# A change to a kernel

A Trainium2 kernel in raw Bass. Each change is traced through the code before it is run; then its result is given, and at the end why.

## The inputs

From the reference program:

~~~python
kernel_name = 'mk_conv_seq_d2_conv_nchw512_r2_c64233'
~~~

The reference program's inputs, by name, type and shape:

~~~text
x: float32 [8, 256, 48, 48]
L0_conv_Wk: float32 [256, 256]
L0_conv_bk: float32 [256]
L0_conv_Wq: float32 [256, 256]
L0_conv_bq: float32 [256]
L0_conv_Wv: float32 [256, 256]
L0_conv_bv: float32 [256]
L0_conv_Wp: float32 [256, 256]
L0_conv_bp: float32 [256]
L1_conv_w_qkv: float32 [768, 256]
L1_conv_w_dw: float32 [768, 1, 5, 5]
L1_conv_w_pw: float32 [96, 8, 8]
L1_conv_w_proj: float32 [256, 512]
L1_conv_bn_gamma: float32 [256]
L1_conv_bn_beta: float32 [256]
~~~

## The kernel

This version passes the check below. Parts that the changes do not touch are left out, as marked.

~~~python
from contextlib import ExitStack
import concourse.bass as bass
from concourse import mybir
from concourse.alu_op_type import AluOpType as ALU
ACT = mybir.ActivationFunctionType
F32 = mybir.dt.float32
F32R = mybir.dt.float32r
AX = mybir.AxisListType
P = 128
NIMG, C, H, W = 8, 256, 48, 48
HW = H * W
CT = C // P
CHUNK = 8 * W
NCH = HW // CHUNK
HEADS0, HD0 = 8, 32
PAIR = 2 * P
NPAIR = HW // PAIR
DIM, SCALE5, PAD = 8, 5, 2
HP, WP = H + 2 * PAD, W + 2 * PAD
NU = 6
PARTS = (1, 2, 1, 2, 0, 0)
HALVES = (0, 0, 1, 1, 0, 1)
EPS_ATT, EPS_BN = 1e-15, 1e-5
DY_PE = 3
NSH = 4
HALF = H // 2
RROWS = HALF + DY_PE - 1
DVE_TAPS = [(dy, dx) for dy in range(SCALE5) for dx in range(SCALE5) if not (dy < DY_PE and dx < NSH)]
NT = len(DVE_TAPS)
DG, AG = 10, HW // (2 * P)
DFIRST = PAD * WP - (DG * 2 * P - H * WP) // 2
assert DFIRST >= 0 and DFIRST + DG * 2 * P <= HP * WP and DFIRST + DG * 2 * P >= (PAD + H) * WP
PRODUCTS = ((0, 0, 0), (0, 1, 0), (2, 0, 1), (2, 1, 1))
SEG = (0, DG, DG + AG, 2 * DG + AG)
NTR = 2 * (DG + AG)
def slot_of(product):
    _, source, half = PRODUCTS[product]
    return 2 * source + half
def wait_count(eng, sem, value):
    if isinstance(value, int) and value <= 0:
        return
    eng.wait_ge(sem, value)
def settle(eng, value):
    return value if isinstance(value, int) else eng.snap(value)
def image_of(array, i):
    return array[i] if isinstance(i, int) else array[bass.ds(i, 1)].rearrange("o p c t -> p (o c) t")
def phase_l0(nc, dram, sem):
    with ExitStack() as ctx:
        def sb(name, shape, dtype=F32):
            return ctx.enter_context(nc.sbuf_tensor(name, shape, dtype))
        def ps(name, shape):
            return ctx.enter_context(nc.psum_tensor(name, shape, F32))
# ... lines 53 to 82 left out
        def ebank(n):
            return ep[:, n % 2, :].rearrange("p (t c) -> p t c", t=2)
# ... lines 85 to 92 left out
        NW = 6
        NE = 2 * NPAIR
        NK = CT * NCH
        PIECES = 4
        PIECE = HW // PIECES
        def piece(array, par, s):
            return array[:, par, :, s * PIECE:(s + 1) * PIECE]
        def split_input(eng, par, it):
            eng.wait_ge(x_in[1 - par], (it + 1 + par) * 16)
            return 1 - par
        block = ctx.enter_context(nc.Block())
        @block.sync
        def _(sp):
            for par in range(2):
                sp.dma_start(xs[:, par], dram["x"][par]).then_inc(x_in[par], 16)
                if par == 0:
                    for dst, name in ((wkqv, "wkqv"), (wp, "wp"), (bqv, "bqv"), (bkp, "bkp"),
                                      (ident, "ident"), (mask32, "mask32")):
                        sp.dma_start(dst[:], dram[name]).then_inc(w_in, 16)
            with sp.Fori(0, NIMG // 2 - 1) as it:
                for par in range(2):
                    written = sp.snap((2 * it + par + 1) * NPAIR)
                    stored = sp.snap((it + 1) * 16)
                    here = sp.snap(2 * it + par)
                    there = sp.snap(2 * it + par + 2)
                    sp.wait_ge(x1_done, written)
                    sp.dma_start(image_of(dram["x1"], here),
                                 xs[:, par]).then_inc(x_out[par], 16)
                    sp.wait_ge(x_out[par], stored)
                    sp.dma_start(xs[:, par], image_of(dram["x"], there)).then_inc(x_in[par], 16)
            for par in range(2):
                n = NIMG - 2 + par
                sp.wait_ge(x1_done, (n + 1) * NPAIR)
                sp.dma_start(dram["x1"][n], xs[:, par]).then_inc(x_out[par], 16)
            for par in range(2):
                sp.wait_ge(x_out[par], 16 * NIMG // 2)
# ... lines 129 to 133 left out
            def product3(out, left, right, start, stop):
                (lhi, llo), (rhi, rlo) = left, right
                nc.tensor.matmul(out, lhi, rhi, start=start, stop=False, skip_group_check=True)
                nc.tensor.matmul(out, lhi, rlo, start=False, stop=False, skip_group_check=True)
                return nc.tensor.matmul(out, llo, rhi, start=False, stop=stop, skip_group_check=True)
            def image(n, par):
                def x_part(kc, first, size):
                    return tuple(x[:, par, kc, first:first + size] for x in (xhi, xlo))
                def w_part(kc, first, size):
                    return tuple(w[:, kc, first:first + size] for w in (whi, wlo))
# ... lines 144 to 240 left out
        def _(act):
            act.wait_ge(w_in, 16 * NW)
            nc.scalar.copy(whi[:], wkqv[:]).then_inc(w_hi, 1)
            def high(par, s):
                nc.scalar.copy(piece(xhi, par, s), piece(xs, par, s)).then_inc(hi_ready, 1)
            act.wait_ge(x_in[0], 16)
            for s in range(PIECES):
                high(0, s)
            def image(n, par, it, nxt):
                def exponentials(g):
                    act.wait_ge(e_filled, n * NE + g + 1)
                    wait_count(act, ctx_step, n * NPAIR + g - 1)
                    nc.scalar.copy(ekT[:, g % 2], ebank(g)).then_inc(e_freed, 1)
                def exp_q(g):
                    act.wait_ge(q_shifted, n * NPAIR + g + 1)
                    nc.scalar.activation(qs[:, g], qs[:, g], ACT.Exp).then_inc(q_exp, 1)
                wait_count(act, e_filled, n * NE)
                for g in range(NK):
                    m, c = g // NCH, g % NCH
                    act.wait_ge(k_filled, n * NK + g + 1)
                    nc.scalar.activation(keys[:, m, c * CHUNK:(c + 1) * CHUNK], kx[:, (g + 1) % 2, :CHUNK],
                                         ACT.Identity, bias=bkp[:, 0, m:m + 1]).then_inc(k_freed, 1)
                wait_count(act, rk_ready, n)
                for m in range(CT):
                    act.wait_ge(nmax_ready, n * CT + m + 1)
                    nc.scalar.activation(keys[:, m, :], keys[:, m, :], ACT.Exp, bias=nmax[:, m:m + 1],
                                         accum_out=ksum[:, m:m + 1]).then_inc(exp_done, 1)
                for g in range(NPAIR):
                    if g >= 2:
                        exponentials(g - 2)
                    exp_q(g)
                    if nxt and 5 <= g < 5 + PIECES:
                        if g == 5:
                            wait_count(act, qv_filled, n * NPAIR)
                        high(split_input(act, par, it), g - 5)
                for g in range(NPAIR - 2, NPAIR):
                    exponentials(g)
                act.wait_ge(m_filled, n + 1)
                act.wait_ge(rk_ready, n + 1)
                wait_count(act, mtlo_ready, n)
                wait_count(act, x_filled, n * NPAIR)
                for h in range(CT):
                    last = nc.scalar.activation(mt[:, h], kx[:, 1, h * C:(h + 1) * C], ACT.Copy, scale=rk[:, h:h + 1])
                last.then_inc(mt_ready, 1)
                act.wait_ge(mt_ready, n + 1)
                nc.scalar.copy(mthi[:], mt[:]).then_inc(mthi_ready, 1)
                for g in range(NPAIR):
                    act.wait_ge(e_filled, n * NE + NPAIR + g + 1)
                    wait_count(act, x_filled, n * NPAIR + (g - 1 if g >= 2 else 0))
                    nc.scalar.copy(qnhi[:, g % 2], ebank(NPAIR + g)).then_inc(e_freed, 1)
            for par in range(2):
                image(par, par, 0, True)
            with act.Fori(1, NIMG // 2 - 1) as it:
                for par in range(2):
                    image(2 * it + par, par, it, True)
            for par in range(2):
                image(NIMG - 2 + par, par, NIMG // 2 - 1, par == 0)
        @block.gpsimd
        def _(pool):
            def image(n):
                for g in range(NPAIR):
                    pool.wait_ge(q_recip, n * NPAIR + g + 1)
                    qh = qs[:, g].rearrange("p t h d -> p (t h) d")
                    nc.gpsimd.tensor_tensor(qh, qh, qrc[:, g % 2].rearrange("p (h o) -> p h o", o=1).to_broadcast(
                        [P, 2 * HEADS0, HD0]), ALU.mult).then_inc(q_ready, 1)
            image(0)
            with pool.Fori(1, NIMG) as n:
                image(n)
        @block.vector
        def _(dve):
# ... lines 311 to 313 left out
            def low(n, par, s):
                dve.wait_ge(hi_ready, n * PIECES + s + 1)
                nc.vector.tensor_tensor(piece(xlo, par, s), piece(xs, par, s), piece(xhi, par, s).bitcast(F32),
                                        ALU.subtract).then_inc(lo_ready, 1)
            for s in range(PIECES):
                low(0, 0, s)
            def image(n, par, nxt):
                def values(g):
                    dve.wait_ge(qv_filled, n * NPAIR + g + 1)
# ... lines 323 to 345 left out
                def low_q(g):
                    dve.wait_ge(e_freed, n * NE + NPAIR + g + 1)
                    wait_count(dve, x_filled, n * NPAIR + (g - 1 if g >= 2 else 0))
                    nc.vector.tensor_tensor(qnlo[:, g % 2], ebank(NPAIR + g), qnhi[:, g % 2].bitcast(F32),
                                            ALU.subtract).then_inc(qnlo_ready, 1)
# ... lines 351 to 359 left out
                for m in range(CT):
                    dve.wait_ge(k_freed, n * NK + (m + 1) * NCH)
                    nc.vector.tensor_reduce(nmax[:, m:m + 1], keys[:, m, :], AX.X, ALU.max,
                                            negate=True).then_inc(nmax_ready, 1)
                for g in range(NPAIR):
                    values(g)
# ... lines 366 to 392 left out
def phase_l1(nc, dram, sem, bnst):
    with ExitStack() as ctx:
        def sb(name, shape, dtype=F32):
            return ctx.enter_context(nc.sbuf_tensor(name, shape, dtype))
        def ps(name, shape):
            return ctx.enter_context(nc.psum_tensor(name, shape, F32))
# ... lines 399 to 430 left out
        (w_in, x_in, zeroed, ones_set, w4_ready, pj_filled, pj_freed, rep_in0, rep_in1, tap_done,
         cv_filled, cv_freed, tr_filled, tr_freed, vk_step, vk_freed,
         vkm_ready, dsel_ready, sa_filled, sa_freed, sb_filled, sb_freed, den_filled, den_freed, r_ready,
         bc_filled, bc_freed, rhi_ready, rlo_ready, spread_ready, y_filled, y_freed, bn_done, y_out) = (
            sem(f"l1_{n}") for n in (
                "w_in x_in zeroed ones_set w4_ready pj_filled pj_freed rep_in0 rep_in1 tap_done "
                "cv_filled cv_freed tr_filled tr_freed vk_step vk_freed "
                "vkm_ready dsel_ready sa_filled sa_freed sb_filled sb_freed den_filled den_freed r_ready "
                "bc_filled bc_freed rhi_ready rlo_ready spread_ready y_filled y_freed bn_done y_out").split())
        rep_in = (rep_in0, rep_in1)
        NW = 10
        NDEN = NCH // 2
        BETWEEN = ((0, 1), (2, 3), (4,), (5,), (6,), (7,), (8, 9))
        def padded(b):
            return qpad[:, b, 0:HP * WP].rearrange("p (r c) -> p r c", r=HP)
        def bc_bank(j):
            return (pj if j < 2 else cv)[:, j % 2]
        def y_bank(k):
            return (tr if k % 4 < 2 else cv)[:, k % 2]
        def unit_at(i, u):
            return (i, u) if u < NU else (i + 1, u - NU)
        block = ctx.enter_context(nc.Block())
        @block.sync
        def _(sp):
            sp.dma_start(x1[:], dram["x1"][0]).then_inc(x_in, 16)
            for dst, name in ((wqkv, "wqkv"), (wproj, "wproj"), (pwbd, "pwbd"), (dws, "dws"), (pw4, "pw4"),
                              (dw4, "dw4"), (ident, "ident"), (mask8, "mask8"), (headsel, "headsel"),
                              (acc[:, 0, 0:8 * P].rearrange("p (c j h) -> p c j h", c=2, j=4), "spread")):
                sp.dma_start(dst if name == "spread" else dst[:], dram[name]).then_inc(w_in, 16)
            def image(i, nxt):
                for u in range(NU):
                    v_proj = settle(sp, i * (NU * NCH) + (u + 1) * NCH)
                    v_half = [settle(sp, (NU * i + u - 1) * NCH + 3 * (h + 1))
                              for h in range(2)]
                    if u == 3:
                        v_y = settle(sp, 2 * NCH * i)
                        at = settle(sp, i - 1)
                        if not isinstance(i, int) or i > 0:
                            sp.wait_ge(y_freed, v_y)
                            store_y(at)
                    if u == NU - 1 and nxt:
                        v_x = settle(sp, i * (NU * NCH) + NU * NCH)
                        at = settle(sp, i + 1)
                        sp.wait_ge(pj_filled, v_x)
                        sp.dma_start(x1[:], image_of(dram["x1"], at)).then_inc(x_in, 16)
                    sp.wait_ge(pj_freed, v_proj)
                    for h in range(2):
                        wait_count(sp, cv_filled, v_half[h])
                        for b in range(4):
                            for s in range(NSH):
                                first = h * HALF * WP + s
                                sp.dma_start(rep[32 * s:32 * s + 32, h, b, :],
                                             qpad[32 * b:32 * b + 32, u % 2, first:first + RROWS * WP]
                                             ).then_inc(rep_in[h], 16)
            def store_y(at):
                sp.dma_start(image_of(dram["y"], at), q[:, 0:2, :]).then_inc(y_out, 16)
            image(0, True)
            with sp.Fori(1, NIMG - 1) as i:
                image(i, True)
            image(NIMG - 1, False)
            sp.wait_ge(y_freed, 2 * NCH * NIMG)
            store_y(NIMG - 1)
            sp.wait_ge(y_out, 16 * NIMG)
        @block.tensor
        def _(pe):
            pe.wait_ge(w_in, 16 * NW)
            pe.wait_ge(w4_ready, 1)
            pe.wait_ge(spread_ready, 1)
            def project(i, u):
                if u == 0:
                    pe.wait_ge(x_in, 16 * i + 16)
                for c in range(NCH):
                    g = i * (NU * NCH) + u * NCH + c
                    wait_count(pe, pj_freed, g - 1)
                    if u == 2 and c == 0:
                        wait_count(pe, bc_freed, 4 * NCH * i)
                    for kc in range(CT):
                        mm = nc.tensor.matmul(pj[:, c % 2, :CHUNK], wqkv[:, kc, u, :],
                                              x1[:, kc, c * CHUNK:(c + 1) * CHUNK],
                                              start=(kc == 0), stop=(kc == CT - 1))
                    mm.then_inc(pj_filled, 1)
            def convolve(i, u):
                for c in range(NCH):
                    half, row = c // (NCH // 2), 8 * (c % (NCH // 2))
                    if c % (NCH // 2) == 0:
                        pe.wait_ge(rep_in[half], (i * NU + u + 1) * (16 * 16))
                    wait_count(pe, cv_freed, i * (NU * NCH) + u * NCH + c - 1)
                    if u == 0 and c == 0:
                        wait_count(pe, bc_freed, 4 * NCH * i)
                    if u == 1 and c == 0:
                        wait_count(pe, y_freed, 2 * NCH * i)
                    if c == 0:
                        pe.wait_ge(tap_done, (i * NU + u + 1) * NT)
                    for b in range(4):
                        taps = rep[:, half, b, :].rearrange("p (r c) -> p r c", c=WP)
                        for dy in range(DY_PE):
                            nc.tensor.matmul(cv[32 * b:32 * b + 32, c % 2, :CHUNK], w4[:, 4 * u + b, dy, :],
                                             taps[:, row + dy:row + dy + 8, 0:W],
                                             start=(dy == 0), stop=False, skip_group_check=True)
                    mm = nc.tensor.matmul(cv[:, c % 2, :CHUNK], pwbd[:, u, :], acc[:, u % 2, c * CHUNK:(c + 1) * CHUNK],
                                          start=False, stop=True, skip_group_check=True)
                    mm.then_inc(cv_filled, 1)
            def product(i, p, groups):
                u, source, half = PRODUCTS[p]
                last = (DG if source == 0 else AG) - 1
                base = i * NTR + SEG[p]
                def step(g):
                    pe.wait_ge(tr_freed, base + g + 1)
                    if g == 0:
                        wait_count(pe, vk_freed, i * 4 + p)
                        pe.wait_ge(ones_set, 1)
                    for t in range(2):
                        mm = nc.tensor.matmul(vk[:, 0:P + 1], kT[:, g % 2, t, :], vT[:, g % 2, t, :],
                                              start=(g == 0 and t == 0), stop=(g == last and t == 1))
                    mm.then_inc(vk_step, 1)
                for g in groups:
                    if g == 0 and source == 0:
                        pe.wait_ge(pj_freed, i * (NU * NCH) + (u + 2) * NCH)
                    if g == 0 and source == 1:
                        pe.wait_ge(cv_freed, i * (NU * NCH) + (u + 2) * NCH)
                    wait_count(pe, tr_freed, base + (g - 1 if g >= 2 else 0))
                    if g == 0 and p:
                        wait_count(pe, y_freed, 2 * NCH * i)
                    for t in range(2):
                        for kv in range(2):
                            if source == 0:
                                first = DFIRST + (2 * g + t) * P
                                src = qpad[:, kv, first:first + P]
                            else:
                                src = kva[:, kv, (2 * g + t) * P:(2 * g + t + 1) * P]
                            mm = nc.tensor.transpose(tr[:, g % 2, (2 * kv + t) * P:(2 * kv + t + 1) * P], src, ident[:])
                    mm.then_inc(tr_filled, 1)
                    if g >= 1:
                        step(g - 1)
                    if g == last:
                        step(g)
            def turn_product(i, p):
                pe.wait_ge(vkm_ready, 4 * i + p + 1)
                wait_count(pe, sb_freed, 4 * i + p)
                nc.tensor.transpose(ao[:, 0:P], vkm[:, p % 2, :], ident[:]).then_inc(sa_filled, 1)
            def project_product(i, p):
                pe.wait_ge(sa_freed, 4 * i + p + 1)
                nc.tensor.matmul(ao[:, P:P + C], vkmT[:, p % 2, :], wproj[:, slot_of(p), :],
                                 start=True, stop=True, skip_group_check=True).then_inc(sb_filled, 1)
            def denominators(i, d):
                if d == 0:
                    pe.wait_ge(sb_freed, 4 * i + 4)
                    pe.wait_ge(dsel_ready, 4 * i + 4)
                    pe.wait_ge(cv_freed, (i + 1) * NU * NCH)
                else:
                    pe.wait_ge(den_freed, i * NDEN + d)
                for j in range(4):
                    for e in range(2):
                        c = 2 * d + e
                        mm = nc.tensor.matmul(ao[32 * j:32 * j + 32, 0:CHUNK], dsel[:, j, e, :],
                                              q[:, j, c * CHUNK:(c + 1) * CHUNK], start=(e == 0), stop=(e == 1),
                                              skip_group_check=True)
                mm.then_inc(den_filled, 1)
            def attend(i, between):
                denominators(i, 0)
                if between:
                    product(i + 1, 0, BETWEEN[0])
                for c in range(NCH):
                    d = c // 2
                    if c % 2 == 0 and d + 1 < NDEN:
                        denominators(i, d + 1)
                    if c % 2 == 0:
                        pe.wait_ge(rhi_ready, i * NDEN + d + 1)
                        pe.wait_ge(rlo_ready, i * NDEN + d + 1)
                    for j in range(4):
                        if c >= 1:
                            pe.wait_ge(bc_freed, 4 * NCH * i + 4 * c + j - 3)
                        elif j == 0 and between:
                            pe.wait_ge(pj_freed, (i + 1) * (NU * NCH) + 2 * NCH)
                        nc.tensor.matmul(bc_bank(j)[:, :CHUNK], spread[:, c % 2, j, :], rhi[:, d % 2, :],
                                         start=True, stop=False)
                        nc.tensor.matmul(bc_bank(j)[:, :CHUNK], spread[:, c % 2, j, :], rlo[:, d % 2, :],
                                         start=False, stop=True).then_inc(bc_filled, 1)
                    if between:
                        product(i + 1, 0, BETWEEN[c + 1])
            def output(i, between):
                pe.wait_ge(bc_freed, 4 * NCH * (i + 1))
                if between:
                    pe.wait_ge(tr_freed, (i + 1) * NTR + DG)
                    pe.wait_ge(cv_freed, (i + 1) * (NU * NCH) + NCH)
                for c in range(NCH):
                    for m in range(CT):
                        k = 2 * c + m
                        if c >= 2:
                            pe.wait_ge(y_freed, 2 * NCH * i + k - 3)
                        for j in range(4):
                            mm = nc.tensor.matmul(y_bank(k)[:, :CHUNK], mt[:, j, m * P:(m + 1) * P],
                                                  q[:, j, c * CHUNK:(c + 1) * CHUNK], start=(j == 0), stop=(j == 3))
                        mm.then_inc(y_filled, 1)
            def image(i, prev, nxt):
                for u in range(NU):
                    if u == 0:
                        if prev:
                            attend(i - 1, True)
                        else:
                            product(i, 0, range(DG))
                    if u == 2:
                        product(i, 2, range(DG))
                    if u == 3:
                        turn_product(i, 2)
                    if u == 2:
                        turn_product(i, 1)
                    convolve(i, u)
                    if u + 2 < NU or nxt:
                        project(*unit_at(i, u + 2))
                    if u == 0 and prev:
                        output(i - 1, True)
                    if u == 0:
                        turn_product(i, 0)
                        project_product(i, 0)
                    if u == 1:
                        product(i, 1, range(AG))
                    if u == 2:
                        project_product(i, 1)
                    if u == 3:
                        project_product(i, 2)
                        product(i, 3, range(AG))
                    if u == 4:
                        turn_product(i, 3)
                    if u == 5:
                        project_product(i, 3)
            project(0, 0)
            project(0, 1)
            image(0, False, True)
            with pe.Fori(1, NIMG - 1) as i:
                image(i, True, True)
            image(NIMG - 1, True, False)
            attend(NIMG - 1, False)
            output(NIMG - 1, False)
        @block.scalar
        def _(act):
            act.wait_ge(w_in, 16 * NW)
            nc.scalar.copy(spread[:], acc[:, 0, 0:8 * P].rearrange("p (c j h) -> p c j h", c=2, j=4)
                           ).then_inc(spread_ready, 1)
            act.wait_ge(zeroed, 1)
            def project(i, u):
                if not (isinstance(i, int) and i == 0 and u < 2):
                    act.wait_ge(tap_done, (i * NU + u - 1) * NT)
                    for h in range(2):
                        act.wait_ge(rep_in[h], (i * NU + u - 1) * 256)
                    if u in (0, 1):
                        act.wait_ge(tr_filled, i * NTR)
                    if u in (2, 3):
                        act.wait_ge(tr_filled, i * NTR + DG)
                    if u in (4, 5):
                        act.wait_ge(tr_filled, i * NTR + SEG[3])
                        if not (isinstance(i, int) and i == 0):
                            act.wait_ge(y_filled, 2 * NCH * i)
                        wait_count(act, bn_done, 2 * NCH * i)
                        wait_count(act, y_out, 16 * i)
                for c in range(NCH):
                    act.wait_ge(pj_filled, i * (NU * NCH) + u * NCH + c + 1)
                    src = pj[:, c % 2, :CHUNK]
                    if PARTS[u] == 0:
                        nc.scalar.activation(q[:, HALVES[u], c * CHUNK:(c + 1) * CHUNK], src, ACT.Relu)
                    dst = padded(u % 2)[:, PAD + 8 * c:PAD + 8 * c + 8, PAD:PAD + W]
                    nc.scalar.copy(dst, src.rearrange("p (r c) -> p r c", c=W)).then_inc(pj_freed, 1)
            def convolve(i, u):
                if u < 4:
                    wait_count(act, tr_filled, i * NTR + (SEG[2] if u >= 2 else 0))
                elif not (isinstance(i, int) and i == 0):
                    act.wait_ge(y_filled, 2 * NCH * i)
                for c in range(NCH):
                    act.wait_ge(cv_filled, i * (NU * NCH) + u * NCH + c + 1)
                    span = slice(c * CHUNK, (c + 1) * CHUNK)
                    if PARTS[u] == 0:
                        dst = q[:, 2 + HALVES[u], span]
                    else:
                        dst = kva[:, PARTS[u] - 1, span]
                    nc.scalar.activation(dst, cv[:, c % 2, :CHUNK], ACT.Copy if PARTS[u] == 2 else ACT.Relu
                                         ).then_inc(cv_freed, 1)
            def product(i, p, groups):
                _, source, _ = PRODUCTS[p]
                last = (DG if source == 0 else AG) - 1
                base = i * NTR + SEG[p]
                for g in groups:
                    act.wait_ge(tr_filled, base + g + 1)
                    wait_count(act, vk_step, base + (g - 1 if g >= 2 else 0))
                    bank = tr[:, g % 2, :].rearrange("p (x t c) -> p x t c", x=2, t=2)
                    nc.scalar.activation(kT[:, g % 2], bank[:, 0], ACT.Relu)
                    nc.scalar.copy(vT[:, g % 2, :, 0:P], bank[:, 1]).then_inc(tr_freed, 1)
                    if g == last:
                        act.wait_ge(vk_step, base + last + 1)
                        wait_count(act, dsel_ready, 4 * i + p - 1)
                        nc.scalar.copy(vkraw[:, p % 2, :], vk[:, 0:P + 1]).then_inc(vk_freed, 1)
            def attend(i, between):
                for d in range(NDEN):
                    if between:
                        product(i + 1, 0, BETWEEN[0] if d == 0 else BETWEEN[2 * d - 1] + BETWEEN[2 * d])
                    act.wait_ge(r_ready, i * NDEN + d + 1)
                    wait_count(act, bc_filled, 4 * NCH * i + (8 if d == 2 else 0))
                    nc.scalar.copy(rhi[:, d % 2, :], rcp[:, d * CHUNK:(d + 1) * CHUNK]).then_inc(rhi_ready, 1)
                if between:
                    product(i + 1, 0, BETWEEN[2 * NDEN - 1] + BETWEEN[2 * NDEN])
            def turn_product(i, p):
                act.wait_ge(sa_filled, 4 * i + p + 1)
                nc.scalar.copy(vkmT[:, p % 2, :], ao[:, 0:P]).then_inc(sa_freed, 1)
            def project_product(i, p):
                act.wait_ge(sb_filled, 4 * i + p + 1)
                if not (isinstance(i, int) and i == 0):
                    act.wait_ge(y_filled, 2 * NCH * i)
                nc.scalar.copy(mt[:, slot_of(p), :], ao[:, P:P + C]).then_inc(sb_freed, 1)
            def output(i):
                for c in range(NCH):
                    for m in range(CT):
                        act.wait_ge(y_filled, 2 * NCH * i + 2 * c + 2)
                        nc.scalar.copy(q[:, m, c * CHUNK:(c + 1) * CHUNK], y_bank(2 * c + m)[:, :CHUNK]
                                       ).then_inc(y_freed, 1)
            def image(i, prev, nxt):
                for u in range(NU):
                    if u == 0:
                        if prev:
                            attend(i - 1, True)
                        else:
                            product(i, 0, range(DG))
                    if u == 2:
                        product(i, 2, range(DG))
                    if u == 3:
                        turn_product(i, 2)
                    if u == 2:
                        turn_product(i, 1)
                    convolve(i, u)
                    if u + 2 < NU or nxt:
                        project(*unit_at(i, u + 2))
                    if u == 0 and prev:
                        output(i - 1)
                    if u == 0:
                        turn_product(i, 0)
                        project_product(i, 0)
                    if u == 1:
                        product(i, 1, range(AG))
                    if u == 2:
                        project_product(i, 1)
                    if u == 3:
                        project_product(i, 2)
                        product(i, 3, range(AG))
                    if u == 4:
                        turn_product(i, 3)
                    if u == 5:
                        project_product(i, 3)
            project(0, 0)
            project(0, 1)
            image(0, False, True)
            with act.Fori(1, NIMG - 1) as i:
                image(i, True, True)
            image(NIMG - 1, True, False)
            attend(NIMG - 1, False)
            output(NIMG - 1)
        @block.gpsimd
        def _(pool):
            nc.gpsimd.memset(qpad[:], 0.0).then_inc(zeroed, 1)
            nc.gpsimd.memset(vT[:, :, :, P:P + 1], 1.0).then_inc(ones_set, 1)
            pool.wait_ge(w_in, 16 * NW)
            def image(i):
                for p in range(4):
                    pool.wait_ge(vk_freed, 4 * i + p + 1)
                    if p >= 2:
                        pool.wait_ge(sa_filled, 4 * i + p - 1)
                    else:
                        wait_count(pool, sa_filled, 4 * i)
                    nc.gpsimd.tensor_tensor(vkm[:, p % 2, :], vkraw[:, p % 2, 0:P], mask8[:], ALU.mult).then_inc(vkm_ready, 1)
                    wait_count(pool, den_filled, NDEN * i)
                    nc.gpsimd.tensor_tensor(dsel[:, slot_of(p)].rearrange("p e h -> p (e h)"),
                                            headsel[:].rearrange("p e h -> p (e h)"),
                                            vkraw[:, p % 2, P:P + 1].to_broadcast([P, 64]), ALU.mult
                                            ).then_inc(dsel_ready, 1)
            def attend(i):
                for d in range(NDEN):
                    pool.wait_ge(rhi_ready, i * NDEN + d + 1)
                    wait_count(pool, bc_filled, 4 * NCH * i + (8 if d == 2 else 0))
                    nc.gpsimd.tensor_tensor(rlo[:, d % 2, :], rcp[:, d * CHUNK:(d + 1) * CHUNK],
                                            rhi[:, d % 2, :].bitcast(F32), ALU.subtract).then_inc(rlo_ready, 1)
            image(0)
            with pool.Fori(1, NIMG) as i:
                attend(i - 1)
                image(i)
            attend(NIMG - 1)
        @block.vector
        def _(dve):
            dve.wait_ge(w_in, 16 * NW)
            dve.wait_ge(spread_ready, 1)
            nc.vector.tensor_tensor(w4[:], pw4[:].rearrange("p b (o c) -> p b o c", o=1).to_broadcast([P, NU * 4, DY_PE, 32]),
                                    dw4[:].rearrange("p b (r o) -> p b r o", o=1).to_broadcast([P, NU * 4, DY_PE, 32]),
                                    ALU.mult).then_inc(w4_ready, 1)
            def taps(i, u):
                dve.wait_ge(pj_freed, i * (NU * NCH) + (u + 1) * NCH)
                wait_count(dve, cv_filled, (i * NU + u - 1) * NCH)
                a = acc[:, u % 2].rearrange("p (r c) -> p r c", c=W)
                for k, (dy, dx) in enumerate(DVE_TAPS):
                    src = padded(u % 2)[:, dy:dy + H, dx:dx + W]
                    w = dws[:, u, SCALE5 * dy + dx:SCALE5 * dy + dx + 1]
                    if k == 0:
                        op = nc.vector.tensor_scalar(a, src, w, None, ALU.mult)
                    else:
                        dve.wait_ge(tap_done, (i * NU + u) * NT + k)
                        op = nc.vector.scalar_tensor_tensor(out=a, in0=src, scalar=w, in1=a, op0=ALU.mult, op1=ALU.add)
                    op.then_inc(tap_done, 1)
            def reciprocals(i, d):
                dve.wait_ge(den_filled, i * NDEN + d + 1)
                r = rcp[:, d * CHUNK:(d + 1) * CHUNK]
                nc.vector.tensor_scalar(r, ao[:, 0:CHUNK], EPS_ATT, None, ALU.add).then_inc(den_freed, 1)
                dve.wait_ge(den_freed, i * NDEN + d + 1)
                nc.vector.reciprocal(r, r).then_inc(r_ready, 1)
            def attend(i):
                reciprocals(i, 0)
                for c in range(NCH):
                    if c % 2 == 0 and c // 2 + 1 < NDEN:
                        reciprocals(i, c // 2 + 1)
                    for j in range(4):
                        k = 4 * c + j
                        dve.wait_ge(bc_filled, 4 * NCH * i + k + 1)
                        qc = q[:, j, c * CHUNK:(c + 1) * CHUNK]
                        nc.vector.tensor_tensor(qc, qc, bc_bank(j)[:, :CHUNK], ALU.mult).then_inc(bc_freed, 1)
            def statistics(i):
                for c in range(NCH):
                    for m in range(CT):
                        dve.wait_ge(y_freed, 2 * NCH * i + 2 * c + m + 1)
                        nc.vector.bn_stats(bnst_at(i, m, c), q[:, m, c * CHUNK:(c + 1) * CHUNK]).then_inc(bn_done, 1)
            def bnst_at(i, m, c):
                if isinstance(i, int):
                    return bnst[:, m, i, c, :]
                return bnst[:, m, bass.ds(i, 1), c, :].rearrange("p o s -> p (o s)")
            def image(i, prev):
                taps(i, 0)
                if prev:
                    attend(i - 1)
                taps(i, 1)
                taps(i, 2)
                if prev:
                    statistics(i - 1)
                for u in range(3, NU):
                    taps(i, u)
            image(0, False)
            with dve.Fori(1, NIMG) as i:
                image(i, True)
            attend(NIMG - 1)
            statistics(NIMG - 1)
def phase_out(nc, dram, sem, bnst):
    with ExitStack() as ctx:
        def sb(name, shape):
            return ctx.enter_context(nc.sbuf_tensor(name, shape, F32))
        RING = 4
# ... lines 878 to 893 left out
        def _(sp):
            sp.dma_start(gb[:], dram["gb"]).then_inc(g_in, 16)
            for n in range(NIMG):
                r = n % RING
                if n >= RING:
                    sp.wait_ge(store[r], 16 * (n // RING))
                sp.dma_start(yb[:, r], dram["y"][n]).then_inc(load[r], 16)
                sp.dma_start(xb[:, r], dram["x1"][n]).then_inc(load[r], 16)
        @block.gpsimd
        def _(pool):
            for n in range(NIMG):
                r = n % RING
                pool.wait_ge(summed, n + 1)
                pool.dma_start(dram["out"][n], yb[:, r]).then_inc(store[r], 16)
            for r in range(RING):
                pool.wait_ge(store[r], 16 * (NIMG // RING))
        @block.scalar
        def _(act):
            act.wait_ge(stat, CT + 1)
            nc.scalar.activation(rt[:], ve[:], ACT.Sqrt).then_inc(root, 1)
            act.wait_ge(stat, CT + 9)
            for n in range(NIMG):
                r = n % RING
                act.wait_ge(load[r], 32 * (n // RING + 1))
                for m in range(CT):
                    last = nc.scalar.activation(yb[:, r, m], yb[:, r, m], ACT.Identity, bias=sh[:, m:m + 1], scale=sc[:, m:m + 1])
                last.then_inc(scaled, 1)
        @block.vector
        def _(dve):
            done = [0]
            def step(op):
                done[0] += 1
                op.then_inc(stat, 1)
                dve.wait_ge(stat, done[0])
            for m in range(CT):
                step(nc.vector.bn_aggr(agg[:, m], bnst[:, m].rearrange("p i c s -> p (i c s)")))
            step(nc.vector.tensor_scalar(ve[:], agg[:, :, 1], EPS_BN, None, ALU.add))
            dve.wait_ge(root, 1)
            dve.wait_ge(g_in, 16)
            step(nc.vector.reciprocal(r0[:], rt[:]))
            step(nc.vector.tensor_tensor(t0[:], r0[:], r0[:], ALU.mult))
            step(nc.vector.tensor_tensor(t0[:], t0[:], ve[:], ALU.mult))
            step(nc.vector.tensor_scalar(t0[:], t0[:], -0.5, 1.5, ALU.mult, ALU.add))
            step(nc.vector.tensor_tensor(r0[:], r0[:], t0[:], ALU.mult))
            step(nc.vector.tensor_tensor(sc[:], r0[:], gb[:, 0], ALU.mult))
            step(nc.vector.tensor_tensor(t0[:], agg[:, :, 0], sc[:], ALU.mult))
            nc.vector.tensor_tensor(sh[:], gb[:, 1], t0[:], ALU.subtract).then_inc(stat, 1)
            for n in range(NIMG):
                r = n % RING
                dve.wait_ge(scaled, n + 1)
                nc.vector.tensor_tensor(yb[:, r], yb[:, r], xb[:, r], ALU.add).then_inc(summed, 1)
def build(nc, dram):
    with ExitStack() as ctx:
        def sem(name):
            return ctx.enter_context(nc.semaphore(name))
        bnst = ctx.enter_context(nc.sbuf_tensor("bnst", [P, CT, NIMG, NCH, 6], F32))
# ... lines 950 to 952 left out
def layouts(inputs):
    import numpy as np
    a = {n: np.ascontiguousarray(v) for n, v in inputs.items()}
    def columns(v, parts):
        return v.reshape(parts, P).T
# ... lines 958 to 975 left out
    out["pw4"] = np.tile(blocks.reshape(NU * 4, 32, 32).transpose(1, 0, 2), (NSH, 1, 1))
# ... lines 977 to 992 left out
def kernel(**inputs):
# ... lines 994 to 997 left out
    arrays, dram = {}, {}
    for name, a in layouts(inputs).items():
        arrays[f"in_{name}"] = a
        dram[name] = nc.dram_tensor(f"in_{name}", a.shape, mybir.dt.from_np(a.dtype), kind="ExternalInput").ap()
    for name in ("x1", "y"):
        dram[name] = nc.dram_tensor(f"scratch_{name}", (NIMG, P, CT, HW), F32).ap()
    dram["out"] = nc.dram_tensor("out_0", (NIMG, P, CT, HW), F32, kind="ExternalOutput").ap()
# ... lines 1005 to 1009 left out
~~~

## The check

Each version is built for the chip and then run in the instruction-level simulator with its race detector on. The run must end, and the outputs must be finite and agree with the reference within bounds. A version can fail by a data race, a semaphore race, a deadlock, NaN or inf, wrong values, a read of memory that it has not written, or a refusal by the build. The simulator fills memory that was never written with NaN and refuses most reads of bytes that still belong to an earlier tile.

## Change 1, to the kernel above

~~~diff
--- before.py
+++ after.py
@@ -440,7 +440,8 @@
         rep_in = (rep_in0, rep_in1)
         NW = 10
         NDEN = NCH // 2
-        BETWEEN = ((0, 1), (2, 3), (4,), (5,), (6,), (7,), (8, 9))
+        Y_CHUNKS = {1: (0, 1, 2), 2: (3, 4, 5)}
+        Y_STORED = 3
         def padded(b):
             return qpad[:, b, 0:HP * WP].rearrange("p (r c) -> p r c", r=HP)
         def bc_bank(j):
@@ -462,7 +463,7 @@
                     v_proj = settle(sp, i * (NU * NCH) + (u + 1) * NCH)
                     v_half = [settle(sp, (NU * i + u - 1) * NCH + 3 * (h + 1))
                               for h in range(2)]
-                    if u == 3:
+                    if u == Y_STORED:
                         v_y = settle(sp, 2 * NCH * i)
                         at = settle(sp, i - 1)
                         if not isinstance(i, int) or i > 0:
@@ -483,7 +484,7 @@
                                              qpad[32 * b:32 * b + 32, u % 2, first:first + RROWS * WP]
                                              ).then_inc(rep_in[h], 16)
             def store_y(at):
-                sp.dma_start(image_of(dram["y"], at), q[:, 0:2, :]).then_inc(y_out, 16)
+                sp.dma_start(image_of(dram["y"], at), q[:, 2:4, :]).then_inc(y_out, 16)
             image(0, True)
             with sp.Fori(1, NIMG - 1) as i:
                 image(i, True)
@@ -517,8 +518,8 @@
                     wait_count(pe, cv_freed, i * (NU * NCH) + u * NCH + c - 1)
                     if u == 0 and c == 0:
                         wait_count(pe, bc_freed, 4 * NCH * i)
-                    if u == 1 and c == 0:
-                        wait_count(pe, y_freed, 2 * NCH * i)
+                    if u in (2, 3) and c == 0:
+                        wait_count(pe, y_freed, 2 * NCH * i - (NCH if u == 2 else 0))
                     if c == 0:
                         pe.wait_ge(tap_done, (i * NU + u + 1) * NT)
                     for b in range(4):
@@ -550,7 +551,7 @@
                         pe.wait_ge(cv_freed, i * (NU * NCH) + (u + 2) * NCH)
                     wait_count(pe, tr_freed, base + (g - 1 if g >= 2 else 0))
                     if g == 0 and p:
-                        wait_count(pe, y_freed, 2 * NCH * i)
+                        wait_count(pe, y_freed, 2 * NCH * i - (NCH if p < 3 else 0))
                     for t in range(2):
                         for kv in range(2):
                             if source == 0:
@@ -587,13 +588,15 @@
                                               skip_group_check=True)
                 mm.then_inc(den_filled, 1)
             def attend(i, between):
+                def group(*gs):
+                    if between:
+                        product(i + 1, 0, gs)
                 denominators(i, 0)
-                if between:
-                    product(i + 1, 0, BETWEEN[0])
+                group(0, 1)
+                denominators(i, 1)
+                group(2, 3)
                 for c in range(NCH):
                     d = c // 2
-                    if c % 2 == 0 and d + 1 < NDEN:
-                        denominators(i, d + 1)
                     if c % 2 == 0:
                         pe.wait_ge(rhi_ready, i * NDEN + d + 1)
                         pe.wait_ge(rlo_ready, i * NDEN + d + 1)
@@ -606,17 +609,18 @@
                                          start=True, stop=False)
                         nc.tensor.matmul(bc_bank(j)[:, :CHUNK], spread[:, c % 2, j, :], rlo[:, d % 2, :],
                                          start=False, stop=True).then_inc(bc_filled, 1)
-                    if between:
-                        product(i + 1, 0, BETWEEN[c + 1])
-            def output(i, between):
+                    if c == 0:
+                        denominators(i, 2)
+                    group(c + 4)
+            def output(i, chunks, u):
                 pe.wait_ge(bc_freed, 4 * NCH * (i + 1))
-                if between:
-                    pe.wait_ge(tr_freed, (i + 1) * NTR + DG)
-                    pe.wait_ge(cv_freed, (i + 1) * (NU * NCH) + NCH)
-                for c in range(NCH):
+                if u is not None:
+                    pe.wait_ge(tr_freed, (i + 1) * NTR + (DG if u == 1 else SEG[3]))
+                    pe.wait_ge(cv_freed, (i + 1) * (NU * NCH) + (u + 1) * NCH)
+                for c in chunks:
                     for m in range(CT):
                         k = 2 * c + m
-                        if c >= 2:
+                        if c >= chunks[0] + 2:
                             pe.wait_ge(y_freed, 2 * NCH * i + k - 3)
                         for j in range(4):
                             mm = nc.tensor.matmul(y_bank(k)[:, :CHUNK], mt[:, j, m * P:(m + 1) * P],
@@ -624,34 +628,36 @@
                         mm.then_inc(y_filled, 1)
             def image(i, prev, nxt):
                 for u in range(NU):
-                    if u == 0:
-                        if prev:
-                            attend(i - 1, True)
-                        else:
-                            product(i, 0, range(DG))
+                    if u == 0 and prev:
+                        attend(i - 1, True)
+                    elif u == 0:
+                        product(i, 0, range(DG))
                     if u == 2:
                         product(i, 2, range(DG))
                     if u == 3:
+                        project_product(i, 1)
+                    if u == 5:
+                        turn_product(i, 3)
+                    convolve(i, u)
+                    if u == 2:
+                        if prev:
+                            output(i - 1, Y_CHUNKS[u], u)
+                        project_product(i, 0)
+                    if u == 3:
                         turn_product(i, 2)
+                    if u + 2 < NU or nxt:
+                        project(*unit_at(i, u + 2))
+                    if u == 1:
+                        if prev:
+                            output(i - 1, Y_CHUNKS[u], u)
+                        turn_product(i, 0)
+                        product(i, 1, range(AG))
                     if u == 2:
                         turn_product(i, 1)
-                    convolve(i, u)
-                    if u + 2 < NU or nxt:
-                        project(*unit_at(i, u + 2))
-                    if u == 0 and prev:
-                        output(i - 1, True)
-                    if u == 0:
-                        turn_product(i, 0)
-                        project_product(i, 0)
-                    if u == 1:
-                        product(i, 1, range(AG))
-                    if u == 2:
-                        project_product(i, 1)
                     if u == 3:
                         project_product(i, 2)
+                    if u == 4:
                         product(i, 3, range(AG))
-                    if u == 4:
-                        turn_product(i, 3)
                     if u == 5:
                         project_product(i, 3)
             project(0, 0)
@@ -661,7 +667,7 @@
                 image(i, True, True)
             image(NIMG - 1, True, False)
             attend(NIMG - 1, False)
-            output(NIMG - 1, False)
+            output(NIMG - 1, range(NCH), None)
         @block.scalar
         def _(act):
             act.wait_ge(w_in, 16 * NW)
@@ -679,10 +685,7 @@
                         act.wait_ge(tr_filled, i * NTR + DG)
                     if u in (4, 5):
                         act.wait_ge(tr_filled, i * NTR + SEG[3])
-                        if not (isinstance(i, int) and i == 0):
-                            act.wait_ge(y_filled, 2 * NCH * i)
-                        wait_count(act, bn_done, 2 * NCH * i)
-                        wait_count(act, y_out, 16 * i)
+                        wait_count(act, y_filled, 2 * NCH * i)
                 for c in range(NCH):
                     act.wait_ge(pj_filled, i * (NU * NCH) + u * NCH + c + 1)
                     src = pj[:, c % 2, :CHUNK]
@@ -693,8 +696,9 @@
             def convolve(i, u):
                 if u < 4:
                     wait_count(act, tr_filled, i * NTR + (SEG[2] if u >= 2 else 0))
-                elif not (isinstance(i, int) and i == 0):
-                    act.wait_ge(y_filled, 2 * NCH * i)
+                else:
+                    wait_count(act, bn_done, 2 * NCH * i)
+                    wait_count(act, y_out, 16 * i)
                 for c in range(NCH):
                     act.wait_ge(cv_filled, i * (NU * NCH) + u * NCH + c + 1)
                     span = slice(c * CHUNK, (c + 1) * CHUNK)
@@ -719,14 +723,15 @@
                         wait_count(act, dsel_ready, 4 * i + p - 1)
                         nc.scalar.copy(vkraw[:, p % 2, :], vk[:, 0:P + 1]).then_inc(vk_freed, 1)
             def attend(i, between):
+                groups = ((0, 1), (2, 3), (4, 5, 6))
                 for d in range(NDEN):
                     if between:
-                        product(i + 1, 0, BETWEEN[0] if d == 0 else BETWEEN[2 * d - 1] + BETWEEN[2 * d])
+                        product(i + 1, 0, groups[d])
                     act.wait_ge(r_ready, i * NDEN + d + 1)
                     wait_count(act, bc_filled, 4 * NCH * i + (8 if d == 2 else 0))
                     nc.scalar.copy(rhi[:, d % 2, :], rcp[:, d * CHUNK:(d + 1) * CHUNK]).then_inc(rhi_ready, 1)
                 if between:
-                    product(i + 1, 0, BETWEEN[2 * NDEN - 1] + BETWEEN[2 * NDEN])
+                    product(i + 1, 0, range(groups[-1][-1] + 1, DG))
             def turn_product(i, p):
                 act.wait_ge(sa_filled, 4 * i + p + 1)
                 nc.scalar.copy(vkmT[:, p % 2, :], ao[:, 0:P]).then_inc(sa_freed, 1)
@@ -735,42 +740,44 @@
                 if not (isinstance(i, int) and i == 0):
                     act.wait_ge(y_filled, 2 * NCH * i)
                 nc.scalar.copy(mt[:, slot_of(p), :], ao[:, P:P + C]).then_inc(sb_freed, 1)
-            def output(i):
-                for c in range(NCH):
+            def output(i, chunks):
+                for c in chunks:
                     for m in range(CT):
                         act.wait_ge(y_filled, 2 * NCH * i + 2 * c + 2)
-                        nc.scalar.copy(q[:, m, c * CHUNK:(c + 1) * CHUNK], y_bank(2 * c + m)[:, :CHUNK]
+                        nc.scalar.copy(q[:, 2 + m, c * CHUNK:(c + 1) * CHUNK], y_bank(2 * c + m)[:, :CHUNK]
                                        ).then_inc(y_freed, 1)
             def image(i, prev, nxt):
                 for u in range(NU):
-                    if u == 0:
-                        if prev:
-                            attend(i - 1, True)
-                        else:
-                            product(i, 0, range(DG))
+                    if u == 0 and prev:
+                        attend(i - 1, True)
+                    elif u == 0:
+                        product(i, 0, range(DG))
                     if u == 2:
                         product(i, 2, range(DG))
                     if u == 3:
+                        project_product(i, 1)
+                    if u == 5:
+                        turn_product(i, 3)
+                    convolve(i, u)
+                    if u == 2:
+                        if prev:
+                            output(i - 1, Y_CHUNKS[u])
+                        project_product(i, 0)
+                    if u == 3:
                         turn_product(i, 2)
+                    if u + 2 < NU or nxt:
+                        project(*unit_at(i, u + 2))
+                    if u == 1:
+                        if prev:
+                            output(i - 1, Y_CHUNKS[u])
+                        turn_product(i, 0)
+                        product(i, 1, range(AG))
                     if u == 2:
                         turn_product(i, 1)
-                    convolve(i, u)
-                    if u + 2 < NU or nxt:
-                        project(*unit_at(i, u + 2))
-                    if u == 0 and prev:
-                        output(i - 1)
-                    if u == 0:
-                        turn_product(i, 0)
-                        project_product(i, 0)
-                    if u == 1:
-                        product(i, 1, range(AG))
-                    if u == 2:
-                        project_product(i, 1)
                     if u == 3:
                         project_product(i, 2)
+                    if u == 4:
                         product(i, 3, range(AG))
-                    if u == 4:
-                        turn_product(i, 3)
                     if u == 5:
                         project_product(i, 3)
             project(0, 0)
@@ -780,7 +787,7 @@
                 image(i, True, True)
             image(NIMG - 1, True, False)
             attend(NIMG - 1, False)
-            output(NIMG - 1)
+            output(NIMG - 1, range(NCH))
         @block.gpsimd
         def _(pool):
             nc.gpsimd.memset(qpad[:], 0.0).then_inc(zeroed, 1)
@@ -850,7 +857,7 @@
                 for c in range(NCH):
                     for m in range(CT):
                         dve.wait_ge(y_freed, 2 * NCH * i + 2 * c + m + 1)
-                        nc.vector.bn_stats(bnst_at(i, m, c), q[:, m, c * CHUNK:(c + 1) * CHUNK]).then_inc(bn_done, 1)
+                        nc.vector.bn_stats(bnst_at(i, m, c), q[:, 2 + m, c * CHUNK:(c + 1) * CHUNK]).then_inc(bn_done, 1)
             def bnst_at(i, m, c):
                 if isinstance(i, int):
                     return bnst[:, m, i, c, :]
@@ -859,12 +866,10 @@
                 taps(i, 0)
                 if prev:
                     attend(i - 1)
-                taps(i, 1)
-                taps(i, 2)
-                if prev:
-                    statistics(i - 1)
-                for u in range(3, NU):
+                for u in range(1, NU):
                     taps(i, u)
+                    if u == 3 and prev:
+                        statistics(i - 1)
             image(0, False)
             with dve.Fori(1, NIMG) as i:
                 image(i, True)
~~~

### Trace

1. Hunks in order.
- Constants: `BETWEEN` is replaced by `Y_CHUNKS` and `Y_STORED`.
- SP: y is stored from `q[:, 2:4, :]`, still at u 3.
- PE `convolve`: the `y_freed` wait moves from u 1 to u 2 and 3 (bank cv).
- PE `product`: the `y_freed` count becomes 12i-6 for p 1 and 2 (bank tr).
- PE `attend`: denominators 2 is issued at a new place among the product 0 groups (bank ao).
- PE `output`: takes chunks and a unit, with new `tr_freed` and `cv_freed` counts.
- PE `image`: products, turns and outputs are reordered.
- ACT `project`: units 4 and 5 lose the `bn_done` and `y_out` waits.
- ACT `convolve`: units 4 and 5 gain those two waits and lose `y_filled`.
- ACT `attend`, `output` and `image` follow PE; y goes to `q[:, 2 + m]`.
- DVE: `bn_stats` reads `q[:, 2 + m]`, after taps 3.

2. Numbers: CHUNK is 384, NCH 6, NU 6, DG 10, AG 9, SEG (0, 10, 19, 29), NTR 38, NT 13, NDEN 3. Per image, products 0 to 3 add 10, 9, 10 and 9 to `tr_filled`.

3. `BETWEEN` removal. PE issues groups 0,1 / 2,3 / then 4 to 9 through `group(c + 4)`. ACT takes (0,1), (2,3), (4,5,6), then `range(7, 10)`. Both cover ten groups, in order. Could ACT wait for group 6 before PE may issue it? PE reaches group 6 after chunk 2, and chunk 2 needs `rhi_ready` of d 1, which ACT sets before group 4. Denominators 2 follows chunk 0 and needs `den_freed` 3i+2, which DVE posts in `reciprocals(i, 1)` before it multiplies chunk 0. The new `attend` closes.

4. y in q halves 2 and 3. Does an ACT copy overwrite q before the matmuls of that chunk have read it? `act.wait_ge(y_filled, 2 * NCH * i + 2 * c + 2)` covers both m of chunk c, and all four j are read inside those. `convolve` of units 4 and 5 writes these halves later; `wait_count(act, bn_done, 2 * NCH * i)` and `wait_count(act, y_out, 16 * i)` precede it. Units 4 and 5 of `project` write halves 0 and 1, which `output` reads; `wait_count(act, y_filled, 2 * NCH * i)` protects those.

5. Store and statistics. SP stalls at u 3 for `y_freed` 12i before it issues the rep DMAs of u 3. PE's second output half comes after `convolve(i, 2)` and before `convolve(i, 3)`, so it needs no rep of u 3. DVE reaches statistics after taps 3, which need `pj_freed` of unit 3, projected at u 1. No cycle lies here.

6. The banks of the split output. Chunks 0 to 2 use k 0 to 5: tr for k%4 in 0,1 and cv for 2,3. Before them PE waits for `tr_freed` base+10 and `cv_freed` of two units. Afterwards product 1 at g 0 waits for `y_freed` 12(i-1)+6 = 12i-6, and `convolve` at u 2 for the same count. Chunks 3 to 5 come after `tr_freed` base+29 and `cv_freed` of three units; `convolve` at u 3 then waits for 12i, as does product 3. Each handover has its count.

7. The turns in image 0. PE has turn 0 (u 1), projection 0 and turn 1 (u 2), projection 1, turn 2, projection 2 (u 3), turn 3 and projection 3 (u 5). `wait_count(pe, sb_freed, 4 * i + p)` asks for p earlier projections, and each precedes its turn. Pool's p 3 needs `sa_filled` 2, which turn 1 posts. ACT keeps the same order, so this chain advances.

8. The new place of product 3. In both `image` bodies, after the change, u 4 runs `convolve(i, 4)`, then `project(*unit_at(i, u + 2))`, then `product(i, 3, range(AG))`. With i 0, `unit_at(0, 6)` returns (1, 0). Formerly product 3 ran at u 3, ahead of this projection. Do the waits inside ACT's `project(1, 0)` allow for the new order?

9. ACT, i 1, u 0: the guard `isinstance(i, int) and i == 0 and u < 2` is false, so the waits run. `tap_done` needs 5·13 = 65, taps 0 to 4 of image 0, already required by `convolve(0, 4)`. `rep_in` needs 5·256 = 1280, also met. Then `if u in (0, 1): act.wait_ge(tr_filled, i * NTR)`, untouched by the diff, asks for 38.

10. `tr_filled` at that point: products 0, 1 and 2 of image 0 gave 10+9+10 = 29. The missing nine come only from product 3, which PE issues after its own `project(1, 0)`. Can PE pass that projection without ACT?

11. PE in `project(1, 0)`: `x_in` 32 arrives, since SP at u 5 needs only `pj_filled` 36. Chunk 0 wants `pj_freed` 35 and chunk 1 wants 36; units 0 to 5 have released 36. Chunk 2, g 38, runs `wait_count(pe, pj_freed, g - 1)` = 37. The 37th release is ACT's copy of chunk 0 of this unit, behind the wait for 38 fills. PE waits for `pj_freed` 37, ACT for `tr_filled` 38.

12. Could another engine break the cycle? `tr_filled` is incremented only in PE's `product`, and `pj_freed` only in ACT's `project`. The Trainium skill's PSUM page calls the ScalarE queue strict FIFO, and each engine runs one instruction stream, so neither can skip ahead to product 3. DVE stands at taps for unit 5 or the next image, and SP and Pool have nothing that posts either count.

13. Is anything met earlier? Image 0 contains no output. Its `convolve(0, 2)` overwrites kva after `tr_filled` 19, which product 1 at u 1 supplies; `project(0, 4)` and `project(0, 5)` overwrite qpad after 29, which product 2 at the start of u 2 supplies. The ao accesses are ordered by `sa_freed` and `sb_freed`. No earlier fault shows. The left-out lines of `build` only wrap these parts.

14. Weighing: one fault, met on every schedule in image 0 at u 4. The forecast is that PE halts at chunk 2 of `project(1, 0)` and ACT at `tr_filled` 38, for ever: a deadlock.

Verdict before the run: it deadlocks (chance of passing: 2 in 100).

### Result

The version deadlocked.

~~~text
DeadlockException: Deadlock detected!
simulate(): machine quiescent with 37 timeline(s) still parked — deadlock:
  Core 0: ACT waits for PE, PE waits for ACT.
  The program has branches, so an instruction said to be still to come may never run.
  Core 0: ACT is stuck at I-9329 (EventSemaphore, just before kernel.py:695): l1_tr_filled (Sem146) is 29 and must be >= 38. PE I-6141 (Matmult, kernel.py:562) would add 1, but comes 12 instructions after I-6125, where PE is stuck; 84 more instructions would add to it.
  Core 0: PE is stuck at I-6125 
~~~

## Trying a fix

Steps 9 to 11 found it: ACT's `l1_tr_filled` stands at 29, needs 38, and PE's `product` Matmult would add to it. PE's own wait is cut off after I-6125. The `qpad` write needs only product 2's reads, hence `i * NTR - AG`; product 3 reads `kva`.

~~~diff
--- before.py
+++ after.py
@@ -681,5 +681,5 @@
                         act.wait_ge(rep_in[h], (i * NU + u - 1) * 256)
                     if u in (0, 1):
-                        act.wait_ge(tr_filled, i * NTR)
+                        act.wait_ge(tr_filled, i * NTR - AG)
                     if u in (2, 3):
                         act.wait_ge(tr_filled, i * NTR + DG)
~~~

For `project(1, 0)` the count becomes 29, filled at u 2, so ACT frees the `pj` banks and both engines reach product 3. All transposes that read `qpad` are still counted. The `kva` overwrite in the next image keeps its wait for `i * NTR` in `convolve`. The risk is a fault hidden behind image 0, in the split output or the moved turns; their counts check out when recounted, so a pass is likely. Chance of passing: 90 in 100.

The patched version passed the check.

The patched version passed, so the wait for 38 was the only fault this check met; it was not run on a chip. The patch cures the fault and gives up no part of the change. It lowers the count for unit 1 too, which at u 5 follows product 3 and would have met 38; product 2's reads of `qpad` stay counted there. The forecast's recount of the split output and the turns agrees with the pass.

## Why change 1 failed

A wait must not need increments that are queued behind the work it blocks. The rule comes from the in-order instruction streams of the two engines, each of which stands at its own wait. Before change 1 product 3 ran at u 3, ahead of the projection of the next image, so its fills were complete in time. The Trainium skill's page on debugging hangs lists unsatisfiable semaphore waits as a cause, so a chip would hang too (not run).

The trace in hindsight. The forecast before the run of change 1 was right, and by the real cause. Steps 9 to 11 decided it and hold when recounted, 5·13 = 65 and 5·256 = 1280 included. The result bears out step 13 for image 0: nothing was met earlier. Steps 3 to 6, on `attend` and the split output, concern later images that the deadlocked run did not complete; the patched version keeps those lines and passed the simulator. Step 13 judged the left-out lines of `build` unseen, but the forecast did not rest on them.

To carry over. When a product is moved past a projection in two matching engine streams, recount every cumulative wait in that projection against the increments issued before it in the new order. Ask which buffer the wait protects, since it may need only the products that read that buffer.
